# A change to a kernel

A Trainium2 kernel in raw Bass. Each change is traced through the code before it is run; then its result is given, and at the end why.

## The inputs

From the reference program:

~~~python
kernel_name = 'mk_perceiver_d1_seqx_r4_75b70d'
~~~

The reference program's inputs, by name, type and shape:

~~~text
x: float32 [2, 256, 512]
ctx_2048: float32 [2, 4096, 512]
mask_BxSx4224_bf0: bool [2, 256, 1056]
L0_xattn_wq: float32 [512, 512]
L0_xattn_wk: float32 [512, 512]
L0_xattn_wv: float32 [512, 512]
L0_xattn_wo: float32 [512, 512]
L0_attn_wq: float32 [512, 512]
L0_attn_wk: float32 [512, 512]
L0_attn_wv: float32 [512, 512]
L0_attn_wo: float32 [512, 512]
L0_attn_fq1_w: float32 [32, 32]
L0_attn_fq1_b: float32 [32]
L0_attn_fq2_w: float32 [32, 32]
L0_attn_fq2_b: float32 [32]
L0_attn_fk1_w: float32 [32, 32]
L0_attn_fk1_b: float32 [32]
L0_attn_fk2_w: float32 [32, 32]
L0_attn_fk2_b: float32 [32]
L0_attn_norm_w: float32 [32]
L0_ffn_w_gate: float32 [2048, 512]
L0_ffn_w_up: float32 [2048, 512]
L0_ffn_w_down: float32 [512, 2048]
~~~

## The kernel

This version passes the check below. Parts that the changes do not touch are left out, as marked.

~~~python
import concourse.bass as bass
from concourse import mybir
from contextlib import ExitStack
import numpy as np
B, L, D = 2, 256, 512
KV = 4096
HEADS, DK = 16, 32
FF = 2048
P = 128
QT = L // P
T4 = B * QT
DC = D // P
CH = 512
KT = CH // P
# ... lines 15 to 17 left out
LN_EPS = 1e-5
Q_EPS = 1e-5
RMS_EPS = 1e-5
XSCALE = float(D) ** -0.5
LSCALE = float(DK) ** -0.5
# ... lines 23 to 28 stand in the diff
                    w_gate, w_up, w_down, out):
    fp32 = mybir.dt.float32
    f32r = mybir.dt.float32r
    bf16 = mybir.dt.bfloat16
# ... lines 33 to 43 left out
    with es:
        def sb(name, shape, dt):
            return es.enter_context(nc.sbuf_tensor(name, shape, dt))
        def sem(name):
            return es.enter_context(nc.semaphore(name))
# ... lines 49 to 51 left out
        def raw(ap):
            return ap.bitcast(fp32)
        Q_SLOT, KN_SLOT, VN_SLOT, HT_SLOT, W0_SLOT, W1_SLOT = range(6)
        qT = slot(Q_SLOT)
        knT = slot(KN_SLOT)
        vn = slot(VN_SLOT)
        hT = slot(HT_SLOT)
        w0 = slot(W0_SLOT)
        w1 = slot(W1_SLOT)
        kT = slot(HT_SLOT)
        vbuf = [slot(KN_SLOT), slot(VN_SLOT)]
        pT = [w0[0][:, :, 0:256], w0[1][:, :, 0:256]]
        x_sb = sb("x_sb", [P, T4, D], fp32)
        stage = sb("stage", [P, 2, KT, D], fp32)
        wst = sb("wst", [P, 4, 4 * D], fp32)
        acc = sb("acc", [P, T4, D], fp32)
# ... lines 68 to 78 stand in the diff
        mv = sb("mv", [P, T4, 2], fp32)
        vare = sb("vare", [P, T4], fp32)
        rstd = sb("rstd", [P, T4], fp32)
        mhalf = sb("mhalf", [P, T4], fp32)
        nmc = sb("nmc", [P, QT], fp32)
        nmax = sb("nmax", [P, B, 2, QT], fp32)
        mbias = sb("mbias", [P, QT], fp32)
        mdiff = sb("mdiff", [P, 2, QT], fp32)
        alpha = sb("alpha", [P, 2, QT], fp32)
        rsum = sb("rsum", [P, 2, QT], fp32)
        lsum = sb("lsum", [P, B, QT], fp32)
        lres = sb("lres", [P, B, QT], fp32)
        asum = sb("asum", [P, UNITS], fp32)
        wmean = sb("wmean", [P, 3], fp32)
        wtot = sb("wtot", [P, 3], fp32)
        thr = sb("thr", [P, 2, 3], fp32)
# ... lines 95 to 100 stand in the diff
        amax = sb("amax", [P, T4], fp32)
        qsc = sb("qsc", [P, T4], fp32)
        rsc = sb("rsc", [P, T4], fp32)
        zmax = sb("zmax", [P, 4, T4], fp32)
        ps = es.enter_context(nc.psum_tensor("ps", [P, 8, 512], fp32))
        half = [ps[:, 0:4, :], ps[:, 4:8, :]]
        S = ps[:, 4:6, :]
        PV = ps[:, 6:8, :]
        TPb = ps[:, 0:2, :].rearrange("p a (k q) -> p (a k) q", q=256)
        def bank16(n):
            return ps[:, n:n + 2, :].rearrange("p a n -> p (a n)").bitcast(bf16)
        consts_loaded = sem("consts_loaded")
        x_loaded = [sem(f"x_loaded{n}") for n in range(T4)]
        small_loaded = sem("small_loaded")
        w_loaded = [sem(f"w_loaded{n}") for n in range(4)]
# ... lines 116 to 124 left out
        full = sem("full")
        hi_done = sem("hi_done")
        lo_done = sem("lo_done")
# ... lines 128 to 153 left out
        acc_done = sem("acc_done")
        lrec = sem("lrec")
        a_norm = sem("a_norm")
        x_upd = sem("x_upd")
# ... lines 158 to 169 stand in the diff
        ls_lo = sem("ls_lo")
        lo_full = sem("lo_full")
        o_copied = sem("o_copied")
        o_sq = sem("o_sq")
        ss_full = sem("ss_full")
        o_root = sem("o_root")
        o_rec = sem("o_rec")
        o_norm = sem("o_norm")
        o_hi = sem("o_hi")
        o_lo = sem("o_lo")
        q_amax = sem("q_amax")
# ... lines 181 to 207 left out
        XSRC = [wst[:, n, :].rearrange("p (t d) -> p t d", t=4) for n in range(4)]
        h_sb = acc
        T, PA, PB, PX, U = "transpose", "product, transposed", "product", "product into x", "unit"
        R1 = [(T, XSRC[0], None, w0),
              (T, h_sb, None, hT),
              (T, XSRC[1], None, w1),
              (PA, w0, hT, qT),
              (T, XSRC[2], None, w0),
              (PA, w1, hT, knT),
              (PB, hT, w0, vn),
              (T, XSRC[3], None, w1)]
        R2 = [(T, XSRC[0], None, qT),
              (U, 10, None, None),
              (T, acc, None, kT),
              (T, XSRC[1], None, knT),
              (T, XSRC[2], None, w0),
              (PX, kT, w1, None),
              (U, 11, None, None),
# ... lines 226 to 240 stand in the diff
            return sum(1 if r[0] == U else 4 for r in ROUNDS[:n])
        def splits_before(n):
            return sum(4 for r in ROUNDS[:n] if r[0] in (T, PA, PB))
        def xupds_before(n):
            return sum(4 for r in ROUNDS[:n] if r[0] == PX)
        def banks_free(pe, n, m):
            if n >= 2:
                kind, unit = ROUNDS[n - 2][:2]
                if kind == U:
                    pe.wait_ge(ffn_ev, unit + 1)
                elif kind == PX:
                    pe.wait_ge(x_upd, xupds_before(n - 2) + m + 1)
                else:
                    pe.wait_ge(lo_done, splits_before(n - 2) + m + 1)
        def split(pe, n):
            pe.wait_ge(lo_done, splits_before(n + 1))
        def round_pe(pe, n, tile_ready=None):
            kind, a, b, _ = ROUNDS[n]
            dst = half[n % 2]
            if kind == U:
                banks_free(pe, n, 3)
                for blk in range(16):
                    last = nc.tensor.transpose(bank16(4 * (n % 2))[:, blk * P:(blk + 1) * P],
                                               tern[:, a % 2, blk * P:(blk + 1) * P], identb[:, :])
                last.then_inc(full, 1)
            elif kind == T and tile_ready is not None:
                done, before = tile_ready
                for t in range(T4):
                    pe.wait_ge(done, before + t + 1)
                    for c in range(DC):
                        if t == 0:
                            banks_free(pe, n, c)
                        last = nc.tensor.transpose(dst[:, c, t * P:(t + 1) * P], a[:, t, c * P:(c + 1) * P], ident)
                        if t == T4 - 1:
                            last.then_inc(full, 1)
            elif kind == T:
                for c in range(DC):
                    banks_free(pe, n, c)
                    for t in range(4):
                        last = nc.tensor.transpose(dst[:, c, t * P:(t + 1) * P], a[:, t, c * P:(c + 1) * P],
                                                   ident)
                    last.then_inc(full, 1)
            else:
                for m in range(4):
                    banks_free(pe, n, m)
                    for c in range(DC):
                        for j, (u, v) in enumerate(((0, 0), (0, 1), (1, 0))):
                            last = nc.tensor.matmul(dst[:, m, :], a[u][:, c, m * P:(m + 1) * P], b[v][:, c, :],
                                                    start=(c == 0 and j == 0), stop=(c == DC - 1 and j == 2))
                    last.then_inc(full, 1)
        def round_act(act, n):
            kind, a, _, dst = ROUNDS[n]
            if kind == PX:
                return
            if kind == U:
                act.wait_ge(full, fulls_before(n) + 1)
                nc.scalar.activation(wt8[:, a, :], bank16(4 * (n % 2)), ACT.Copy, saturate=False).then_inc(ffn_ev, 1)
                return
            for m in range(4):
                act.wait_ge(full, fulls_before(n) + m + 1)
                nc.scalar.copy(dst[0][:, m, :], half[n % 2][:, m, :]).then_inc(hi_done, 1)
        def round_dve(dve, n):
            kind, _, _, dst = ROUNDS[n]
            if kind in (U, PX):
                return
            for m in range(4):
                dve.wait_ge(hi_done, splits_before(n) + m + 1)
                nc.vector.tensor_tensor(dst[1][:, m, :], half[n % 2][:, m, :], raw(dst[0][:, m, :]), ALU.subtract)\
                    .then_inc(lo_done, 1)
# ... lines 310 to 313 left out
        def layer_norm(dve, which, n=None, done=None):
            def normalise(t):
                dve.wait_ge(ln_rs, T4 * which + t + 1)
                nc.vector.tensor_scalar(h_sb[:, t, :], x_sb[:, t, :], mv[:, t, 0:1], rstd[:, t:t + 1],
                                        ALU.subtract, ALU.mult).then_inc(h_ready, 1)
            for t in range(T4):
                if which == 0:
                    dve.wait_ge(x_loaded[t], 16)
                else:
                    dve.wait_ge(full, fulls_before(n) + t + 1)
                    nc.vector.tensor_tensor(x_sb[:, t, :], x_sb[:, t, :], half[n % 2][:, t, :], ALU.add).then_inc(x_upd, 1)
                    dve.wait_ge(x_upd, T4 * (which - 1) + t + 1)
                nc.vector.bn_stats(bn[:, t, :], x_sb[:, t, :]).then_inc(ln_bn, 1)
                dve.wait_ge(ln_bn, T4 * which + t + 1)
                nc.vector.bn_aggr(mv[:, t, :], bn[:, t, :]).then_inc(ln_mv, 1)
                dve.wait_ge(ln_mv, T4 * which + t + 1)
                nc.vector.tensor_scalar(vare[:, t:t + 1], mv[:, t, 1:2], LN_EPS, None, ALU.add).then_inc(ln_ve, 1)
                if t:
                    normalise(t - 1)
            normalise(T4 - 1)
# ... lines 334 to 349 left out
        def butterfly(eng, t, s, lo, hi, done):
            w = 8 >> s
            src, dst = ((Y0[t % 2], Y1), (Y1, Y0[t % 2]))[s % 2]
            src = src.rearrange("p (a two w n) -> p a two w n", two=2, w=w, n=P)[:, :, :, :, lo:hi]
            dst = dst.rearrange("p (a two w n) -> p a two w n", two=2, w=w, n=P)[:, :, :, :, lo:hi]
            eng.tensor_tensor(dst[:, :, 0, :, :], src[:, :, 0, :, :], src[:, :, 1, :, :], ALU.add).then_inc(done, 1)
            eng.tensor_tensor(dst[:, :, 1, :, :], src[:, :, 0, :, :], src[:, :, 1, :, :], ALU.subtract).then_inc(done, 1)
        @block.sync
        def _(sp):
            for t in range(T4):
                sp.dma_start(x_sb[:, t, :], x_v[:, t, :]).then_inc(x_loaded[t], 16)
            for n, w in enumerate((xwq, xwk, xwv, xwo)):
                sp.dma_start(XSRC[n], w.rearrange("(t p) d -> p t d", p=P)).then_inc(w_loaded[n], 16)
                if n == 0:
                    sp.dma_start(cst[:, :], consts).then_inc(consts_loaded, 16)
# ... lines 365 to 370 left out
            def load_unit(j):
                if j < 4:
                    sp.wait_ge(full, fulls_before((1, 3, 5, 8)[j]))
                else:
                    sp.wait_ge(ffn_tern, j - 3)
                sp.dma_start(wst[:, j % 4, :].rearrange("p (t h) -> p t h", h=unit_v[j].shape[2]), unit_v[j])\
                    .then_inc(w_loaded[j % 4], 16)
# ... lines 378 to 387 left out
            for n, w in enumerate((awq, awk, awv, awo)):
                sp.wait_ge(ffn_tern, 9 + n)
                sp.dma_start(XSRC[n], w.rearrange("(t p) d -> p t d", p=P)).then_inc(w_loaded[n], 16)
# ... lines 391 to 395 left out
        def _(pool):
            nc.gpsimd.memset(fwn[:, :, :], 0.0).then_inc(pool_init, 1)
# ... lines 398 to 401 left out
            for f, (w, bias) in enumerate(((fq1_w, fq1_b), (fq2_w, fq2_b), (fk1_w, fk1_b), (fk2_w, fk2_b))):
                for m in range(4):
                    pool.dma_start(fwn[32 * m:32 * m + 32, f, 32 * m:32 * m + 32], w).then_inc(small_loaded, 16)
                    pool.dma_start(fb[32 * m:32 * m + 32, f:f + 1], bias.rearrange("(p a) -> p a", a=1))\
                        .then_inc(small_loaded, 16)
            for m in range(4):
                pool.dma_start(nwc[32 * m:32 * m + 32, :], norm_w.rearrange("(p a) -> p a", a=1)).then_inc(small_loaded, 16)
            def value_low(k, par):
                pool.wait_ge(v_hi, k + 1)
                nc.gpsimd.tensor_tensor(vbuf[par][1], stage[:, par, :, :], raw(vbuf[par][0]), ALU.subtract)\
                    .then_inc(v_lo, 1)
            with pool.Fori(0, B * CPB // 2) as i:
# ... lines 414 to 419 stand in the diff
                    if s == 0:
                        pool.wait_ge(y_copied, t + 1)
                    if 4 * t + s:
                        pool.wait_ge(bfly_p, 2 * (4 * t + s))
                    butterfly(nc.gpsimd, t, s, VCOLS, P, bfly_p)
        @block.tensor
        def _(pe):
            pe.wait_ge(consts_loaded, 16)
            for n in range(N1):
                if n in (0, 2, 4, 7):
                    pe.wait_ge(w_loaded[(0, 2, 4, 7).index(n)], 16)
                if n in (3, 5, 6):
                    split(pe, {3: 1, 5: 2, 6: 4}[n])
                round_pe(pe, n, tile_ready=(h_ready, 0) if n == 1 else None)
            PASS = ((0, 0), (0, 1), (1, 0))
# ... lines 435 to 478 left out
            def totals(n):
                pe.wait_ge(pool_init, 3)
                pe.wait_ge(ffn_abs, 4 * (n + 1))
                nc.tensor.matmul(ps[:, 4, 0:UNITS], ones[:, :], asum[:, :], start=True, stop=True).then_inc(ffn_tot, 1)
# ... lines 483 to 527 left out
            step(1, 15, 1, last_chunk=True, unit=9)
            pe.wait_ge(pT_lo, NSTEP)
            pe.wait_ge(acc_done, NSTEP - 1)
            pe.wait_ge(v_lo, B * CPB)
            weigh(vbuf[1], KT, 0)
# ... lines 533 to 602 stand in the diff
                    last = nc.tensor.transpose(bank16(0)[:, c * 512 + t * P:c * 512 + (t + 1) * P],
                                               hq[:, t, c * P:(c + 1) * P], identb[:, :])
            last.then_inc(hqT_full, 1)
            pe.wait_ge(diag_ready, T4)
            for t in range(T4):
                last = nc.tensor.matmul(ps[:, 2, t * P:(t + 1) * P], ones[:, :], probs[:, 1, t * P:(t + 1) * P],
# ... lines 609 to 647 left out
        def _(act):
            for n in range(N1):
                round_act(act, n)
            def magnitudes(j, place, loaded, spare=0):
                act.wait_ge(w_loaded[place], loaded)
# ... lines 653 to 658 left out
            def value_high(k, par, load, waited):
                act.wait_ge(ctx_loaded[par], load)
                act.wait_ge(pv_done, waited)
                nc.scalar.copy(vbuf[par][0], stage[:, par, :, :]).then_inc(v_hi, 1)
            def softmax(g, par, n):
                act.wait_ge(bias_ready, g + 1)
                for q in range(QT):
                    last = nc.scalar.activation(probs[:, q, 0:n], S[:, q, 0:n], ACT.Exp, bias=mbias[:, q:q + 1],
                                                scale=XSCALE, accum_out=rsum[:, par, q:q + 1])
                last.then_inc(probs_ready, 1)
                act.wait_ge(diff_ready, g + 1)
                nc.scalar.activation(alpha[:, par, :], mdiff[:, par, :], ACT.Exp, scale=XSCALE).then_inc(alpha_ready, 1)
            def keys_high(k):
                act.wait_ge(kT_full, k + 1)
                for s in range(2):
                    nc.scalar.copy(kT[0][:, 2 * s:2 * s + 2, :], half[0][:, 2 * s:2 * s + 2, :]).then_inc(kT_hi, 1)
            def probs_high(g, kts):
                act.wait_ge(pT_full, g + 1)
                nc.scalar.copy(pT[0][:, 0:kts, :], TPb[:, 0:kts, :]).then_inc(pT_hi, 1)
# ... lines 678 to 713 left out
            step(11, 1, 96, 12, unit=6, mags=(10, 2, 64))
            step(12, 0, 112, 13, unit=7, mags=(11, 3, 64))
            step(13, 1, 112, 14)
            step(14, 0, 128, 15, unit=8)
# ... lines 718 to 758 stand in the diff
            act.wait_ge(rb_full, 1)
            nc.scalar.copy(rb, ps[:, 2, :]).then_inc(rb_done, 1)
            for i in range(FC):
                act.wait_ge(g_scaled, i + 1)
                nc.scalar.activation(stage[:, 1, i % 4, :], gsc[:, i % 4, :], ACT.Silu).then_inc(g_act, 1)
            def transform_in(t):
# ... lines 765 to 769 left out
                nc.scalar.copy(Y0[t % 2], half[0].rearrange("p a n -> p (a n)")).then_inc(y_copied, 1)
            transform_in(0)
            for t in range(T4):
# ... lines 773 to 780 left out
                nc.scalar.copy(zT, bank16(4).rearrange("p (i n) -> p i n", i=FC)).then_inc(zT_done, 1)
        @block.vector
        def _(dve):
# ... lines 784 to 786 left out
            nc.vector.tensor_copy(identb[:, :], ident).then_inc(inits, 1)
# ... lines 788 to 791 left out
            nc.vector.memset(epsc[:, :], RMS_EPS).then_inc(inits, 1)
            nc.vector.memset(rndc[:, :], ROUND).then_inc(inits, 1)
            dve.wait_ge(full, fulls_before(2))
            nc.vector.memset(acc[:, :, :], 0.0).then_inc(inits, 1)
            dve.wait_ge(inits, 7)
            def thresholds(n):
# ... lines 798 to 801 left out
                nc.vector.tensor_scalar(wmean[:, :], wtot[:, :], 1.0 / (FF * D), Q_EPS, ALU.mult, ALU.max).then_inc(ffn_mean, 1)
                dve.wait_ge(ffn_mean, n + 1)
                nc.vector.tensor_scalar(thr[:, 0, :], wmean[:, :], 0.5, None, ALU.mult).then_inc(ffn_thr, 1)
                nc.vector.tensor_scalar(thr[:, 1, :], wmean[:, :], -0.5, None, ALU.mult).then_inc(ffn_thr, 1)
# ... lines 806 to 817 left out
            def running_max(b, g, par, old, n):
# ... lines 819 to 823 left out
                nc.vector.tensor_scalar(mbias[:, :], nmax[:, b, par, :], XSCALE, None, ALU.mult).then_inc(bias_ready, 1)
# ... lines 825 to 832 left out
            def accumulate(b, g, par):
                dve.wait_ge(alpha_ready, g + 1)
                nc.vector.tensor_tensor(lsum[:, b, :], lsum[:, b, :], alpha[:, par, :], ALU.mult).then_inc(lscaled, 1)
                dve.wait_ge(lscaled, 2 * g + 1)
                nc.vector.tensor_tensor(lsum[:, b, :], lsum[:, b, :], rsum[:, par, :], ALU.add).then_inc(lscaled, 1)
# ... lines 838 to 857 left out
            def normalise(b):
                nc.vector.reciprocal(lres[:, b, :], lsum[:, b, :]).then_inc(lrec, 1)
# ... lines 860 to 878 left out
            def running_max_(b, g, par, old, n):
# ... lines 880 to 884 left out
                nc.vector.tensor_scalar(mbias[:, :], nmax[:, b, par, :], XSCALE, None, ALU.mult).then_inc(bias_ready, 1)
# ... lines 886 to 900 left out
            normalise(0)
            step(1, 14, 0, unit=(8, 2, 0, 0))
            step(1, 15, 1, more=False, unit=(9, 2, 1, 1))
            ternary(10, 2, 2, 0)
# ... lines 905 to 953 stand in the diff
            nc.vector.tensor_scalar(rsc[:, :], amax[:, :], Q_EPS, 1.0 / QB, ALU.max, ALU.mult).then_inc(q_clip, 1)
            dve.wait_ge(q_clip, 1)
            nc.vector.reciprocal(qsc[:, :], rsc[:, :]).then_inc(q_rec, 1)
            dve.wait_ge(q_rec, 1)
            for t in range(T4):
                nc.vector.tensor_scalar(h_sb[:, t, :], h_sb[:, t, :], qsc[:, t:t + 1], ROUND, ALU.mult, ALU.add).then_inc(q_rnd, 1)
            for t in range(T4):
                dve.wait_ge(q_rnd, t + 1)
                nc.vector.tensor_scalar(hq[:, t, :], h_sb[:, t, :], ROUND, QB - 1, ALU.subtract, ALU.min).then_inc(hq_ready, 1)
            for t in range(T4):
                nc.vector.tensor_scalar(probs[:, 1, t * P:(t + 1) * P], ident, rsc[:, t:t + 1], wmean[:, 0:1], ALU.mult,
                                        ALU.mult).then_inc(diag_ready, 1)
            dve.wait_ge(rb_done, 1)
            for i in range(FC + 1):
                if i < FC:
# ... lines 969 to 971 left out
                    nc.vector.tensor_tensor(gsc[:, i % 4, :], ps[:, 2 * (i % 4), :], rb, ALU.mult).then_inc(g_scaled, 1)
# ... lines 973 to 977 left out
            nc.vector.tensor_scalar(zmax[:, 3, :], rsc[:, :], wmean[:, 1:2], float(FF) ** -0.5, ALU.mult, ALU.mult).then_inc(z_t, 1)
            dve.wait_ge(z_t, 1)
            def finish(t):
                dve.wait_ge(dn_full, t + 1)
                nc.vector.scalar_tensor_tensor(out=x_sb[:, t, :], in0=ps[:, 6 + t % 2, :], scalar=zmax[:, 1, t:t + 1],
                                               in1=x_sb[:, t, :], op0=ALU.mult, op1=ALU.add).then_inc(y_out, 1)
            for t in range(T4):
# ... lines 985 to 997 left out
                nc.vector.reciprocal(zmax[:, 2, t:t + 1], zmax[:, 1, t:t + 1]).then_inc(z_amax, 1)
# ... lines 999 to 1001 left out
                nc.vector.tensor_scalar(zmax[:, 1, t:t + 1], zmax[:, 1, t:t + 1], wmean[:, 2:3], 1.0 / QB, ALU.mult, ALU.mult)\
# ... lines 1003 to 1008 left out
                nc.vector.tensor_scalar(zq, Y0[t % 2], ROUND, QB - 1, ALU.subtract, ALU.min).then_inc(z_ready, 1)
            finish(T4 - 1)
_INS = ["x", "ctx_2048", "L0_xattn_wq", "L0_xattn_wk", "L0_xattn_wv", "L0_xattn_wo",
        "L0_attn_wq", "L0_attn_wk", "L0_attn_wv", "L0_attn_wo", "L0_attn_fq1_w", "L0_attn_fq1_b", "L0_attn_fq2_w",
        "L0_attn_fq2_b", "L0_attn_fk1_w", "L0_attn_fk1_b", "L0_attn_fk2_w", "L0_attn_fk2_b", "L0_attn_norm_w",
        "L0_ffn_w_gate", "L0_ffn_w_up", "L0_ffn_w_down"]
def constants():
    n = np.arange(P)
# ... lines 1017 to 1026 stand in the diff
    nc = bacc.Bacc("TRN2", target_bir_lowering=False, num_devices=1)
    arrays, args = {}, []
    given = [(n, np.ascontiguousarray(inputs[n])) for n in _INS]
    given.insert(2, ("consts", constants()))
    for name, a in given:
        arrays[f"in_{name}"] = a
        args.append(nc.dram_tensor(f"in_{name}", a.shape, mybir.dt.from_np(a.dtype), kind="ExternalInput").ap())
    o = nc.dram_tensor("out_x", (B, L, D), mybir.dt.float32, kind="ExternalOutput").ap()
# ... lines 1035 to 1037 left out
~~~

## The check

Each version is built for the chip and then run in the instruction-level simulator with its race detector on. The run must end, and the outputs must be finite and agree with the reference within bounds. A version can fail by a data race, a semaphore race, a deadlock, NaN or inf, wrong values, a read of memory that it has not written, or a refusal by the build. The simulator fills memory that was never written with NaN and refuses most reads of bytes that still belong to an earlier tile.

## Change 1, to the kernel above

~~~diff
--- before.py
+++ after.py
@@ -23,6 +23,7 @@
 QB = 128.0
 ROUND = 12582912.0
 LOWEST = -3.0e38
+CW = 7 * P + 2 * HEADS - DC
 UNITS = 12
 def perceiver_layer(nc, x, ctx, consts, xwq, xwk, xwv, xwo, awq, awk, awv, awo,
                     fq1_w, fq1_b, fq2_w, fq2_b, fk1_w, fk1_b, fk2_w, fk2_b, norm_w,
@@ -68,11 +69,12 @@
         probs = sb("probs", [P, QT, CH], fp32)
         wt8 = sb("wt8", [P, UNITS, 4 * D], fp8)
         tern = sb("tern", [P, 2, 4 * D], bf16)
-        cst = sb("cst", [P, 6 * P], fp32)
+        cst = sb("cst", [P, CW], fp32)
         ident = cst[:, 0:P]
         hada = cst[:, P:2 * P]
-        smask = cst[:, 2 * P:5 * P]
-        heads = cst[:, 5 * P:6 * P]
+        smask = cst[:, 2 * P:3 * P]
+        spread = cst[0:HEADS, 3 * P:7 * P]
+        gather = cst[:, 7 * P:CW]
         identb = sb("identb", [P, P], bf16)
         ones = sb("ones", [P, P], fp32)
         bn = sb("bn", [P, T4, 6], fp32)
@@ -95,6 +97,7 @@
         epsc = sb("epsc", [P, 1], fp32)
         rndc = sb("rndc", [P, 1], fp32)
         fb = sb("fb", [P, 4], fp32)
+        fbs = sb("fbs", [P, 1], fp32)
         nwc = sb("nwc", [P, 1], fp32)
         fwn = sb("fwn", [P, 4, P], fp32)
         fwT = sb("fwT", [P, 2, 4, P], f32r)
@@ -158,12 +161,21 @@
         fw_full = sem("fw_full")
         fw_hi = sem("fw_hi")
         fw_lo = sem("fw_lo")
-        f1_full = sem("f1_full")
-        f2_full = sem("f2_full")
-        f1_done = sem("f1_done")
-        f_prod = sem("f_prod")
-        f_hi = sem("f_hi")
-        f_lo = sem("f_lo")
+        fq_full = sem("fq_full")
+        fk_full = sem("fk_full")
+        fq_bias = sem("fq_bias")
+        fk_bias = sem("fk_bias")
+        q_prod = sem("q_prod")
+        k_prod = sem("k_prod")
+        qm_zero = sem("qm_zero")
+        qm_hi = sem("qm_hi")
+        qm_lo = sem("qm_lo")
+        k_hi = sem("k_hi")
+        k_lo = sem("k_lo")
+        bias_scaled = sem("bias_scaled")
+        table = sem("table")
+        bc_full = sem("bc_full")
+        ls_off = sem("ls_off")
         ls_full = sem("ls_full")
         ls_mask = sem("ls_mask")
         ls_hi = sem("ls_hi")
@@ -226,15 +238,24 @@
               (T, h_sb, None, hT),
               (PB, hT, w0, vn),
               (PA, qT, hT, w0),
-              (PA, knT, hT, w1),
-              (T, XSRC[3], None, knT)]
-        R3 = [(PX, qT, knT, None)]
+              (PA, knT, hT, w1)]
+        R3 = [(T, XSRC[3], None, w0),
+              (PX, None, w0, None)]
         Q1T, K1T, V1 = w0, w1, vn
-        smT = [[p[:, :, 0:3 * P] for p in w] for w in (w0, w1)]
+        K2T = w1
+        Qm = qT
+        smT = [[p[:, 0:3, :] for p in w] for w in (knT, hT)]
+        BLOCKS = ((0, 0), (1, 1), (0, 1))
+        f1q, f1k, prodQ, prodK = (stage[:, 0, r, :].rearrange("p (a n) -> p a n", a=2) for r in range(4))
+        masked = stage[:, 1, :, :].rearrange("p (a b) n -> p a b n", a=2)
         osq = wst[:, 0, :].rearrange("p (e n) -> p e n", e=4)
-        ort = wst[:, 1, :].rearrange("p (e n) -> p e n", e=4)
-        orc = wst[:, 2, :].rearrange("p (e n) -> p e n", e=4)
-        Q2T, K2T = qT, hT
+        ort = wst[0:HEADS, 1, 0:B * L].rearrange("p (b n) -> p b n", b=B)
+        orr = wst[0:HEADS, 1, B * L:2 * B * L].rearrange("p (b n) -> p b n", b=B)
+        onorm = wst[:, 2, :].rearrange("p (e n) -> p e n", e=4)
+        def o_part(b, h, v):
+            if b == 0:
+                return (knT, hT)[h][v][:, 3, :].rearrange("p (e n) -> p e n", e=2)
+            return qT[v][:, 2 * h:2 * h + 2, 0:L]
         ROUNDS = R1 + R2 + R3
         N1, N2 = len(R1), len(R1) + len(R2)
         def fulls_before(n):
@@ -414,6 +435,34 @@
                 for s in range(2):
                     value_low(2 * i + s, s)
             inverse_root(pool, 1)
+            pool.wait_ge(full, fulls_before(N2 - 1))
+            for v in range(2):
+                nc.gpsimd.memset(Qm[v], 0.0).then_inc(qm_zero, 1)
+            pool.wait_ge(qm_zero, 2)
+            def maps_split(u):
+                b, e = u // 4, u % 4
+                cols = slice(b * L, (b + 1) * L)
+                pool.wait_ge(k_prod, u + 1)
+                nc.gpsimd.tensor_copy(K2T[0][:, e, cols], prodK[:, u % 2, :]).then_inc(k_hi, 1)
+                pool.wait_ge(k_hi, u + 1)
+                nc.gpsimd.tensor_tensor(K2T[1][:, e, cols], prodK[:, u % 2, :], raw(K2T[0][:, e, cols]), ALU.subtract)\
+                    .then_inc(k_lo, 1)
+                pool.wait_ge(qm_hi, u + 1)
+                for m in range(4):
+                    rows = slice(32 * m, 32 * m + 32)
+                    place = slice(u % 2 * L, (u % 2 + 1) * L)
+                    last = nc.gpsimd.tensor_tensor(Qm[1][rows, m, place], prodQ[rows, u % 2, :], raw(Qm[0][rows, m, place]),
+                                                   ALU.subtract)
+                last.then_inc(qm_lo, 1)
+            maps_split(0)
+            maps_split(1)
+            for u in range(7):
+                if u < 6:
+                    maps_split(u + 2)
+                b, e = u // 4, u % 4
+                pool.wait_ge(o_copied, u + 1)
+                nc.gpsimd.tensor_tensor(osq[:, e, b * L:(b + 1) * L], acc[:, e, b * L:(b + 1) * L],
+                                        acc[:, e, b * L:(b + 1) * L], ALU.mult).then_inc(o_sq, 1)
             inverse_root(pool, 2)
             for t in range(T4):
                 for s in range(4):
@@ -533,70 +582,123 @@
             pe.wait_ge(ffn_ev, 10)
             for n in range(N1, N2):
                 kind, r = ROUNDS[n][0], n - N1
-                if r in (0, 3, 4, 11):
-                    pe.wait_ge(w_loaded[(0, 3, 4, 11).index(r)], 16 * 5)
+                if r in (0, 3, 4):
+                    pe.wait_ge(w_loaded[(0, 3, 4).index(r)], 16 * 5)
                 if kind == U:
                     pe.wait_ge(ffn_tern, ROUNDS[n][1] + 1)
                 if r in (5, 8):
                     split(pe, N1 + {5: 2, 8: 7}[r])
+                if r == 8:
+                    pe.wait_ge(fw_lo, 1)
                 round_pe(pe, n, tile_ready={2: (a_norm, 0), 7: (h_ready, T4)}.get(r))
-            pe.wait_ge(small_loaded, 16 * 36)
-            split(pe, N2 - 2)
-            for f in range(4):
-                last = nc.tensor.transpose(ps[:, 0, f * P:(f + 1) * P], fwn[:, f, :], ident)
-            last.then_inc(fw_full, 1)
-            pe.wait_ge(fw_lo, 1)
-            split(pe, N2 - 1)
-            for s, src in enumerate((Q1T, K1T)):
-                if s:
-                    pe.wait_ge(f_prod, 4)
-                for e in range(4):
+                if r == 6:
+                    pe.wait_ge(small_loaded, 16 * 36)
+                    for f in range(4):
+                        last = nc.tensor.transpose(ps[:, 2, f * P:(f + 1) * P], fwn[:, f, :], ident)
+                    last.then_inc(fw_full, 1)
+            def feature_maps(u):
+                b, e = u // 4, u % 4
+                for s, (src, ready, done) in enumerate(((Q1T, q_prod, fq_full), (K1T, k_prod, fk_full))):
+                    if u:
+                        pe.wait_ge(ready, u)
+                    elif s:
+                        split(pe, N2 - 1)
+                    else:
+                        split(pe, N2 - 2)
                     for f in range(2):
-                        for j, (u, v) in enumerate(PASS):
-                            last = nc.tensor.matmul(ps[:, 4 * f + e, :], fwT[:, u, 2 * s + f, :], src[v][:, e, :],
-                                                    start=(j == 0), stop=(j == 2))
-                        last.then_inc((f1_full, f2_full)[f], 1)
-            pe.wait_ge(f_lo, 2)
-            pe.wait_ge(f_prod, 8)
+                        for j, (p, q) in enumerate(PASS):
+                            last = nc.tensor.matmul(ps[:, 6 + s, f * L:(f + 1) * L], fwT[:, p, 2 * s + f, :],
+                                                    src[q][:, e, b * L:(b + 1) * L], start=(j == 0), stop=(j == 2))
+                    last.then_inc(done, 1)
             def lin_scores(u):
-                e, b = u // 2, u % 2
-                if u >= 1:
+                b, e = u // 4, u % 4
+                pe.wait_ge(k_lo, u + 1)
+                pe.wait_ge(qm_lo, u + 1)
+                if u:
                     pe.wait_ge(ls_mask, u)
-                for m in range(4):
-                    rows = slice(32 * m, 32 * m + 32)
-                    for t in range(2):
-                        for j, (p, q) in enumerate(PASS):
-                            last = nc.tensor.matmul(ps[:, m, 256 * t:256 + 128 * t],
-                                                    K2T[p][rows, e, b * L + t * P:b * L + (t + 1) * P],
-                                                    Q2T[q][rows, e, b * L + t * P:(b + 1) * L],
-                                                    start=(j == 0), stop=(j == 2), tile_position=(32 * m, 0))
+                    pe.wait_ge(ls_lo, 2 * u - 1)
+                for n, (kt, qt) in enumerate(BLOCKS):
+                    for j, (p, q) in enumerate(PASS):
+                        last = nc.tensor.matmul(ps[:, n, :], K2T[p][:, e, b * L + kt * P:b * L + (kt + 1) * P],
+                                                Qm[q][:, :, u % 2 * L + qt * P:u % 2 * L + (qt + 1) * P],
+                                                start=(j == 0), stop=(j == 2))
                 last.then_inc(ls_full, 1)
             def lin_out(u):
-                e, b = u // 2, u % 2
-                pe.wait_ge(ls_lo, u + 1)
-                if u >= 2:
-                    pe.wait_ge(o_copied, u - 1)
+                b, e = u // 4, u % 4
+                pe.wait_ge(ls_lo, 2 * u + 2)
+                if u:
+                    pe.wait_ge(o_copied, u)
                 cols = slice(e * P, (e + 1) * P)
-                for m in range(4):
-                    dst = ps[:, 4 + 2 * (u % 2) + m // 2, (m % 2) * L:(m % 2 + 1) * L]
-                    for j, (p, q) in enumerate(PASS):
-                        nc.tensor.matmul(dst, V1[p][:, 2 * b, cols], smT[u % 2][q][:, m, 0:2 * P], start=(j == 0), stop=False)
-                    for j, (p, q) in enumerate(PASS):
-                        last = nc.tensor.matmul(dst[:, P:2 * P], V1[p][:, 2 * b + 1, cols], smT[u % 2][q][:, m, 2 * P:3 * P],
-                                                start=False, stop=(j == 2))
+                for bank, terms in ((4, ((0, 0),)), (5, ((0, 2), (1, 1)))):
+                    for i, (kt, n) in enumerate(terms):
+                        for j, (p, q) in enumerate(PASS):
+                            last = nc.tensor.matmul(ps[:, bank, :], V1[p][:, 2 * b + kt, cols], smT[u % 2][q][:, n, :],
+                                                    start=(i == 0 and j == 0), stop=(i == len(terms) - 1 and j == 2))
                 last.then_inc(lo_full, 1)
+            def sum_squares(u):
+                b, e = u // 4, u % 4
+                pe.wait_ge(o_sq, u + 1)
+                if u == 4:
+                    pe.wait_ge(o_norm, 2)
+                nc.tensor.matmul(ps[0:HEADS, 3, 0:L], gather[:, DC * (3 - e):DC * (3 - e) + HEADS],
+                                 osq[:, e, b * L:(b + 1) * L], start=(e == 0), stop=(e == 3)).then_inc(ss_full, 1)
+            def spread_root(b, h, bank):
+                pe.wait_ge(o_rec, b + 1)
+                for e in (2 * h, 2 * h + 1):
+                    last = nc.tensor.matmul(ps[:, bank, e % 2 * L:(e % 2 + 1) * L], spread[:, e * P:(e + 1) * P], orr[:, b, :],
+                                            start=True, stop=True)
+                last.then_inc(bc_full, 1)
+            def transpose_out_weight(h):
+                for c in (2 * h, 2 * h + 1):
+                    if h:
+                        pe.wait_ge(lo_done, splits_before(N2) + c - 1)
+                    for t in range(4):
+                        last = nc.tensor.transpose(ps[:, 6 + c % 2, t * P:(t + 1) * P], XSRC[3][:, t, c * P:(c + 1) * P], ident)
+                    last.then_inc(full, 1)
+            def out_product(m):
+                b, q0 = m // QT, m % QT * P
+                for c in range(DC):
+                    for j, (u, v) in enumerate(PASS):
+                        last = nc.tensor.matmul(ps[:, m, :], o_part(b, c // 2, u)[:, c % 2, q0:q0 + P], w0[v][:, c, :],
+                                                start=(c == 0 and j == 0), stop=(c == DC - 1 and j == 2))
+                last.then_inc(full, 1)
+            feature_maps(0)
+            feature_maps(1)
             lin_scores(0)
             for u in range(8):
+                if u < 6:
+                    feature_maps(u + 2)
+                if u == 6:
+                    pe.wait_ge(w_loaded[3], 16 * 5)
+                    pe.wait_ge(q_prod, 8)
+                    pe.wait_ge(k_prod, 8)
+                    transpose_out_weight(0)
+                if u == 7:
+                    transpose_out_weight(1)
+                    for v in (4, 5):
+                        sum_squares(v)
                 if u < 7:
                     lin_scores(u + 1)
+                if 1 <= u < 5:
+                    sum_squares(u - 1)
+                if u in (5, 6):
+                    if u == 6:
+                        pe.wait_ge(o_norm, 1)
+                    spread_root(0, u - 5, 3)
                 lin_out(u)
+            sum_squares(6)
             pe.wait_ge(ls_mask, 8)
-            for e in range(4):
-                pe.wait_ge(o_sq, e + 1)
-                nc.tensor.matmul(ps[:, e, :], heads, osq[:, e, :], start=True, stop=True).then_inc(ss_full, 1)
+            pe.wait_ge(ls_lo, 16)
+            pe.wait_ge(o_lo, 2)
+            split(pe, N2)
+            out_product(0)
+            sum_squares(7)
+            out_product(1)
+            for h in range(2):
+                spread_root(1, h, 6 + h)
             pe.wait_ge(o_lo, 4)
-            pe.wait_ge(o_copied, 8)
-            round_pe(pe, N2)
+            out_product(2)
+            out_product(3)
             pe.wait_ge(hq_ready, T4)
             for c in range(DC):
                 for t in range(T4):
@@ -718,41 +820,77 @@
             step(15, 1, 128, 16, more=False, unit=9)
             for n in range(N1, N2):
                 round_act(act, n)
-            act.wait_ge(fw_full, 1)
-            nc.scalar.copy(fwT[:, 0, :, :], ps[:, 0, :].rearrange("p (f n) -> p f n", f=4)).then_inc(fw_hi, 1)
-            for s in range(2):
-                dst = (Q2T, K2T)[s]
-                for e in range(4):
-                    act.wait_ge(f1_full, 4 * s + e + 1)
-                    if s:
-                        act.wait_ge(f_prod, e + 1)
-                    nc.scalar.activation(stage[:, 0, e, :], ps[:, e, :], ACT.Identity, bias=fb[:, 2 * s:2 * s + 1])\
-                        .then_inc(f1_done, 1)
-                act.wait_ge(f_prod, 4 * s + 4)
-                nc.scalar.copy(dst[0], stage[:, 1, :, :]).then_inc(f_hi, 1)
+                if ROUNDS[n][:2] == (U, 11):
+                    act.wait_ge(fw_full, 1)
+                    nc.scalar.copy(fwT[:, 0, :, :], ps[:, 2, :].rearrange("p (f n) -> p f n", f=4)).then_inc(fw_hi, 1)
+            def maps_bias(u):
+                for src, dst, bias, scale, given, used, done in (
+                        (6, f1q, fbs[:, 0:1], LSCALE, fq_full, q_prod, fq_bias), (7, f1k, fb[:, 2:3], 1.0, fk_full, k_prod, fk_bias)):
+                    act.wait_ge(given, u + 1)
+                    if u >= 2:
+                        act.wait_ge(used, u - 1)
+                    nc.scalar.activation(dst[:, u % 2, :], ps[:, src, 0:L], ACT.Identity, bias=bias, scale=scale)\
+                        .then_inc(done, 1)
+            def queries_high(u):
+                act.wait_ge(q_prod, u + 1)
+                if u >= 2:
+                    act.wait_ge(ls_full, u - 1)
+                for m in range(4):
+                    rows = slice(32 * m, 32 * m + 32)
+                    last = nc.scalar.copy(Qm[0][rows, m, u % 2 * L:(u % 2 + 1) * L], prodQ[rows, u % 2, :])
+                last.then_inc(qm_hi, 1)
+            def scores_high(u):
+                act.wait_ge(ls_full, u + 1)
+                if u >= 2:
+                    act.wait_ge(lo_full, u - 1)
+                nc.scalar.copy(smT[u % 2][0][:, 2, :], ps[:, 2, :]).then_inc(ls_off, 1)
+                act.wait_ge(ls_mask, u + 1)
+                nc.scalar.copy(smT[u % 2][0][:, 0:2, :], masked[:, u % 2, :, :]).then_inc(ls_hi, 1)
             def out_copy(u):
-                e, b = u // 2, u % 2
+                b, e = u // 4, u % 4
                 act.wait_ge(lo_full, u + 1)
                 for m in range(4):
                     rows = slice(32 * m, 32 * m + 32)
-                    last = nc.scalar.copy(acc[rows, e, b * L:(b + 1) * L],
-                                          ps[rows, 4 + 2 * (u % 2) + m // 2, (m % 2) * L:(m % 2 + 1) * L])
+                    last = nc.scalar.copy(acc[rows, e, b * L:(b + 1) * L].rearrange("p (a n) -> p a n", a=2),
+                                          ps[rows, 4:6, m * P:(m + 1) * P])
                 last.then_inc(o_copied, 1)
-                if b:
-                    act.wait_ge(o_copied, u + 1)
-                    nc.scalar.activation(osq[:, e, :], acc[:, e, :], ACT.Square).then_inc(o_sq, 1)
+            def root(b):
+                act.wait_ge(ss_full, 4 * b + 4)
+                nc.scalar.activation(ort[:, b, :], ps[0:HEADS, 3, 0:L], ACT.Sqrt, scale=1.0 / DK, bias=epsc[0:HEADS, 0:1])\
+                    .then_inc(o_root, 1)
+            def out_high(b, h):
+                act.wait_ge(o_norm, 2 * b + h + 1)
+                nc.scalar.copy(o_part(b, h, 0), onorm[:, 2 * h:2 * h + 2, b * L:(b + 1) * L]).then_inc(o_hi, 1)
+            nc.scalar.activation(ort[:, 1, 0:1], epsc[0:HEADS, 0:1], ACT.Sqrt).then_inc(table, 1)
+            act.wait_ge(table, 1)
+            act.wait_ge(bias_scaled, 1)
+            maps_bias(0)
+            act.wait_ge(qm_zero, 2)
+            queries_high(0)
+            maps_bias(1)
+            queries_high(1)
+            scores_high(0)
             for u in range(8):
-                act.wait_ge(ls_mask, u + 1)
-                nc.scalar.copy(smT[u % 2][0], stage[:, u % 2, :, 0:3 * P]).then_inc(ls_hi, 1)
-                if u:
-                    out_copy(u - 1)
-            out_copy(7)
-            for e in range(4):
-                act.wait_ge(ss_full, e + 1)
-                nc.scalar.activation(ort[:, e, :], ps[:, e, :], ACT.Sqrt, scale=1.0 / DK, bias=epsc[:, 0:1]).then_inc(o_root, 1)
-            for e in range(4):
-                act.wait_ge(o_norm, e + 1)
-                nc.scalar.copy(qT[0][:, e, :], orc[:, e, :]).then_inc(o_hi, 1)
+                if u < 6:
+                    maps_bias(u + 2)
+                    queries_high(u + 2)
+                if u >= 6:
+                    for c in (2 * u - 12, 2 * u - 11):
+                        act.wait_ge(full, fulls_before(N2) + c + 1)
+                        nc.scalar.copy(w0[0][:, c, :], ps[:, 6 + c % 2, :]).then_inc(hi_done, 1)
+                if u < 7:
+                    scores_high(u + 1)
+                if u == 4:
+                    root(0)
+                if u >= 6:
+                    out_high(0, u - 6)
+                out_copy(u)
+                if u == 7:
+                    act.wait_ge(o_copied, 8)
+                    nc.scalar.activation(osq[:, 3, L:2 * L], acc[:, 3, L:2 * L], ACT.Square).then_inc(o_sq, 1)
+            root(1)
+            for h in range(2):
+                out_high(1, h)
             act.wait_ge(hqT_full, 1)
             act.wait_ge(hq_ready, T4)
             nc.scalar.copy(hqT, bank16(0).rearrange("p (c n) -> p c n", c=DC)).then_inc(hqT_done, 1)
@@ -905,49 +1043,75 @@
             ternary(11, 2, 3, 1)
             accumulate(B - 1, NSTEP - 1, 1)
             normalise(1)
+            dve.wait_ge(small_loaded, 16 * 36)
+            nc.vector.tensor_scalar(fbs[:, :], fb[:, 0:1], LSCALE, None, ALU.mult).then_inc(bias_scaled, 1)
             for n in range(N1, N2):
                 round_dve(dve, n)
                 if ROUNDS[n][0] == PX:
                     layer_norm(dve, 1, n)
-            dve.wait_ge(fw_hi, 1)
-            nc.vector.tensor_tensor(fwT[:, 1, :, :], ps[:, 0, :].rearrange("p (f n) -> p f n", f=4), raw(fwT[:, 0, :, :]),
-                                    ALU.subtract).then_inc(fw_lo, 1)
-            for s in range(2):
-                dst = (Q2T, K2T)[s]
-                if s:
-                    dve.wait_ge(f_hi, 1)
-                for e in range(4):
-                    dve.wait_ge(f1_done, 4 * s + e + 1)
-                    dve.wait_ge(f2_full, 4 * s + e + 1)
-                    if s and e == 0:
-                        dve.wait_ge(f_lo, 1)
-                    nc.vector.scalar_tensor_tensor(out=stage[:, 1, e, :], in0=ps[:, 4 + e, :],
-                                                   scalar=fb[:, 2 * s + 1:2 * s + 2], in1=stage[:, 0, e, :],
-                                                   op0=ALU.add, op1=ALU.mult).then_inc(f_prod, 1)
-                dve.wait_ge(f_hi, s + 1)
-                nc.vector.tensor_tensor(dst[1], stage[:, 1, :, :], raw(dst[0]), ALU.subtract).then_inc(f_lo, 1)
-            dve.wait_ge(f_lo, 2)
+                    dve.wait_ge(fw_hi, 1)
+                    nc.vector.tensor_tensor(fwT[:, 1, :, :], ps[:, 2, :].rearrange("p (f n) -> p f n", f=4),
+                                            raw(fwT[:, 0, :, :]), ALU.subtract).then_inc(fw_lo, 1)
+            def maps_product(u):
+                for src, f1, bias, dst, given, used, done in (
+                        (6, f1q, 1, prodQ, fq_bias, qm_lo, q_prod), (7, f1k, 3, prodK, fk_bias, k_lo, k_prod)):
+                    dve.wait_ge(given, u + 1)
+                    if u >= 2:
+                        dve.wait_ge(used, u - 1)
+                    nc.vector.scalar_tensor_tensor(out=dst[:, u % 2, :], in0=ps[:, src, L:2 * L], scalar=fb[:, bias:bias + 1],
+                                                   in1=f1[:, u % 2, :], op0=ALU.add, op1=ALU.mult).then_inc(done, 1)
+            def mask_scores(u):
+                dve.wait_ge(ls_full, u + 1)
+                nc.vector.tensor_tensor(masked[:, u % 2, :, :].rearrange("p a (m n) -> p (a m) n", n=P),
+                                        ps[:, 0:2, :].rearrange("p a (m n) -> p (a m) n", n=P),
+                                        smask.unsqueeze(1).to_broadcast([P, 8, P]), ALU.mult).then_inc(ls_mask, 1)
+            def scores_low(u):
+                dve.wait_ge(ls_off, u + 1)
+                nc.vector.tensor_tensor(smT[u % 2][1][:, 2, :], ps[:, 2, :], raw(smT[u % 2][0][:, 2, :]), ALU.subtract)\
+                    .then_inc(ls_lo, 1)
+                dve.wait_ge(ls_hi, u + 1)
+                nc.vector.tensor_tensor(smT[u % 2][1][:, 0:2, :], masked[:, u % 2, :, :], raw(smT[u % 2][0][:, 0:2, :]),
+                                        ALU.subtract).then_inc(ls_lo, 1)
+            def inverse(b):
+                dve.wait_ge(o_root, b + 1)
+                nc.vector.reciprocal(orr[:, b, :], ort[:, b, :]).then_inc(o_rec, 1)
+            def out_norm(b, h, bank):
+                dve.wait_ge(bc_full, 2 * b + h + 1)
+                nc.vector.scalar_tensor_tensor(out=onorm[:, 2 * h:2 * h + 2, b * L:(b + 1) * L],
+                                               in0=acc[:, 2 * h:2 * h + 2, b * L:(b + 1) * L], scalar=nwc[:, 0:1],
+                                               in1=ps[:, bank, :].rearrange("p (e n) -> p e n", e=2),
+                                               op0=ALU.mult, op1=ALU.mult).then_inc(o_norm, 1)
+            def out_low(b, h):
+                dve.wait_ge(o_hi, 2 * b + h + 1)
+                nc.vector.tensor_tensor(o_part(b, h, 1), onorm[:, 2 * h:2 * h + 2, b * L:(b + 1) * L], raw(o_part(b, h, 0)),
+                                        ALU.subtract).then_inc(o_lo, 1)
+            maps_product(0)
+            maps_product(1)
+            mask_scores(0)
+            scores_low(0)
             for u in range(8):
-                dve.wait_ge(ls_full, u + 1)
-                nc.vector.tensor_tensor(stage[:, u % 2, :, 0:3 * P], half[0][:, :, 0:3 * P],
-                                        smask.unsqueeze(1).to_broadcast([P, 4, 3 * P]), ALU.mult).then_inc(ls_mask, 1)
-                if u >= 2:
-                    dve.wait_ge(lo_full, u - 1)
-                dve.wait_ge(ls_hi, u + 1)
-                nc.vector.tensor_tensor(smT[u % 2][1], stage[:, u % 2, :, 0:3 * P], raw(smT[u % 2][0]), ALU.subtract)\
-                    .then_inc(ls_lo, 1)
-            for e in range(4):
-                dve.wait_ge(o_root, e + 1)
-                nc.vector.reciprocal(orc[:, e, :], ort[:, e, :]).then_inc(o_rec, 1)
-                dve.wait_ge(o_rec, e + 1)
-                nc.vector.scalar_tensor_tensor(out=orc[:, e, :], in0=acc[:, e, :], scalar=nwc[:, 0:1], in1=orc[:, e, :],
-                                               op0=ALU.mult, op1=ALU.mult).then_inc(o_norm, 1)
-                if e:
-                    dve.wait_ge(o_hi, e)
-                    nc.vector.tensor_tensor(qT[1][:, e - 1, :], orc[:, e - 1, :], raw(qT[0][:, e - 1, :]), ALU.subtract).then_inc(o_lo, 1)
-            dve.wait_ge(o_hi, 4)
-            nc.vector.tensor_tensor(qT[1][:, 3, :], orc[:, 3, :], raw(qT[0][:, 3, :]), ALU.subtract).then_inc(o_lo, 1)
-            layer_norm(dve, 2, N2)
+                if u < 6:
+                    maps_product(u + 2)
+                if u < 7:
+                    mask_scores(u + 1)
+                if u >= 6:
+                    for c in (2 * u - 12, 2 * u - 11):
+                        dve.wait_ge(hi_done, splits_before(N2) + c + 1)
+                        nc.vector.tensor_tensor(w0[1][:, c, :], ps[:, 6 + c % 2, :], raw(w0[0][:, c, :]), ALU.subtract)\
+                            .then_inc(lo_done, 1)
+                if u < 7:
+                    scores_low(u + 1)
+                if u == 4:
+                    inverse(0)
+                if u in (5, 6):
+                    out_norm(0, u - 5, 3)
+                if u >= 6:
+                    out_low(0, u - 6)
+            inverse(1)
+            for h in range(2):
+                out_norm(1, h, 6 + h)
+                out_low(1, h)
+            layer_norm(dve, 2, N2 + 1)
             dve.wait_ge(h_ready, 3 * T4)
             nc.vector.tensor_reduce(amax[:, :], h_sb[:, :, :], AX.X, ALU.max, apply_absolute_value=True).then_inc(q_amax, 1)
             dve.wait_ge(q_amax, 1)
@@ -1017,10 +1181,12 @@
     had = np.ones((1, 1), np.float32)
     while had.shape[0] < P:
         had = np.block([[had, had], [had, -had]])
-    causal = np.where(n[:, None] <= n[None, :], LSCALE, 0.0)
-    full = np.full((P, P), LSCALE)
-    head = (n[:, None] // DK == n[None, :] // DK).astype(np.float32)
-    return np.concatenate([np.eye(P), had, causal, full, causal, head], axis=1).astype(np.float32)
+    causal = n[:, None] <= n[None, :]
+    spread = np.zeros((P, DC * P))
+    spread[:HEADS] = np.arange(HEADS)[:, None] == (np.arange(DC)[:, None] * DC + n[None, :] // DK).reshape(1, -1)
+    gather = np.zeros((P, 2 * HEADS - DC))
+    gather[n, HEADS - DC + n // DK] = 1.0
+    return np.concatenate([np.eye(P), had, causal, spread, gather], axis=1).astype(np.float32)
 def kernel(**inputs):
     import concourse.bacc as bacc
     from concourse.bass_utils import run_bass_kernel_spmd as run
~~~

### Trace

1. Hunks in order.
   - `CW` is added. `cst` becomes [P, 924], with a single `smask`, a 16-row `spread` and a `gather`. `fbs` is added.
   - The old `f1_*`, `f2_*`, `f_*` semaphores go. `q_prod`, `k_prod`, `qm_*`, `k_hi`, `k_lo`, `bc_full`, `ls_off` and others arrive.
   - R2 loses its last T round. R3 becomes T into `w0`, then PX. `Qm = qT`, `K2T = w1`, and `smT` lies in `knT`/`hT`. `osq`, `ort`, `orr` and `onorm` lie in `wst` places 0 to 2.
   - Pool gets the `Qm` memsets, `maps_split`, and squares for u = 0..6 on `o_sq`.
   - PE gets the weight transposes in bank 2, feature maps in banks 6/7, scores in 0..2, output in 4/5, sums in 3, and out products in 0..3.
   - ACT gets bias, high halves, copies, roots and one square for u = 7, also on `o_sq`.
   - DVE gets products, masks, low halves and norms, then `layer_norm(dve, 2, N2 + 1)`.
   - `constants()` is rebuilt.

2. Constants. The width is 128+128+128+512+28 = 924, and CW = 896+32-4 = 924. `gather` sets column 12+n//32. The slice for e starts at 4(3-e), so a head lands at 12+m-12+4e = 4e+m, inside 0..15. `spread` gives 4e+n//32 on the same rows. The indices agree. LSCALE leaves the mask and enters through `scale=LSCALE` with `fbs`, which is written by `bias_scaled`; ACT waits on that semaphore. Closed.

3. Rounds. R2 now has 11 entries, so N1 = 8 and N2 = 19. r=6 is n=14 in half 0, and it uses banks 0 and 1 for the bf16 unit. The weight transposes go to bank 2 after `banks_free(pe, 14, 3)`, so round 12 has been evacuated. DVE makes `fw_lo` after the PX layer norm, and r=8 (n=16, half 0) waits on it. Could PE at r=7 need DVE while DVE waits for `fw_hi`? The `h_ready` increments come before that wait, and PE issued `fw_full` before r=7. No cycle.

4. Feature maps. Bank 6 waits for `split(pe, N2 - 2)`, that is, round 17 in half 1. Bank 7 waits through round 18. For u=1, PE waits `q_prod` ≥ 1 and `k_prod` ≥ 1. ACT reads columns 0:256, and DVE reads 256:512 only after `fq_bias` ≥ u+1, so the two never read one bank together. `K2T` overlays `K1T`: Pool writes slice (e,b) only after `k_prod` u+1, which follows PE's read of it.

5. `Qm`. Pool waits `full` ≥ fulls_before(18), so round 17, the last reader of `qT`, is done. The memset precedes ACT's writes by `qm_zero` ≥ 2. For u=2, ACT waits `ls_full` ≥ 1 before reusing half 0, and Pool's low half waits `qm_hi` ≥ 3. For u=7 the waits are `ls_full` ≥ 6 and `qm_hi` ≥ 8. Four separate 32-row copies fill a block diagonal, and the zeros in the other blocks survive.

6. Scores. `lin_scores(1)` waits `ls_mask` ≥ 1 and `ls_lo` ≥ 1; the first low increment of u=0 is the bank-2 one. For u=7 the wait is `ls_lo` ≥ 13 = 2·6+1, again the bank-2 one. ACT's read of bank 2 precedes DVE's through `ls_off`. `smT` reuse at u=2 waits `lo_full` ≥ 1, and DVE follows through `ls_off`/`ls_hi`. The tiles occupy rows 0:3 of `knT`/`hT`, leaving row 3 for `o_part(0,...)`. Closed.

7. Is there a cycle in the pipeline? At u=0, PE needs `q_prod` 2 and `k_prod` 2. DVE's `maps_product(2)` needs `qm_lo` 1, which Pool gives in `maps_split(0)`. ACT's `queries_high(2)` needs `ls_full` 1, already issued by PE. Pool then waits `o_copied` 1, from `lin_out(0)`. At u=5, DVE's `out_norm(0,0,3)` needs `spread_root` at PE u=5, which needs `inverse(0)` at DVE u=4. At u=7, `sum_squares(4)` needs `o_norm` 2, from DVE u=6, whose spread PE issued at u=6. It progresses.

8. Banks 6/7 and 0..3 late. The out-weight transposes wait `q_prod` 8 and `k_prod` 8. c=2 waits the c=0 split and c=3 the c=1 split. `out_product(0)` waits `ls_mask` 8, `ls_lo` 16, `o_lo` 2 and `split(pe, N2)`. The spreads into 6/7 follow that same split. `out_product(3)` uses bank 3 after `o_lo` 4, beyond `root(1)`. The layer norm reads `half[(20)%2]` = half 0 with `full` at fulls_before(20)+t+1, matching the four products.

9. `o_sq`. Pool: `pool.wait_ge(o_copied, u + 1)`, then `.then_inc(o_sq, 1)` for u=0..6, which makes seven increments. ACT: after `act.wait_ge(o_copied, 8)`, the square of `acc[:, 3, L:2 * L]` also does `.then_inc(o_sq, 1)`. PE: `pe.wait_ge(o_sq, u + 1)`. Can ACT's increment stand in for one of Pool's?
   - Waits for 5 and 6 stand before `lin_out(7)` in PE's queue. ACT's square needs `o_copied` 8, hence `lo_full` 8, hence `lin_out(7)`. Those waits are met by Pool alone.
   - `sum_squares(6)` stands after `lin_out(7)` and waits `o_sq` ≥ 7. At that point Pool may have posted 6, with square 6 still in flight after `o_copied` 7. ACT can copy unit 7, square it and post. The count is 7 without `osq[:, 2, L:2L]` written.

10. Does anything else order Pool's square 6 before ACT's square? ACT's waits in its u=7 trip are `full`, `o_norm` 2, `lo_full` 8 and `o_copied` 8. `o_norm` 2 rests on `ss_full` 4, so on squares 0..3. `full` rests on PE, whose latest `o_sq` wait before `lin_out(7)` is 6. Pool's seventh square feeds none of them. PE's other waits before `sum_squares(6)` include none that implies it. So 7 can be met by two different sets of increments. The wait for 8 in `sum_squares(7)` needs all of them and is sound. Timing probably favours Pool, since ACT also has copies and `out_high(0, 1)` to do, but timing is not an order.

11. Remaining places. `ort[:, 1, 0:1]` is written by the table warm-up, ordered by `table`, and rewritten by `root(1)`. `o_part(1,...)` reuses `qT` after `o_norm` 3, behind all score matmuls. `out_high` and `out_low` are chained by `o_hi`. Whether the builder takes a Pool memset on the f32r view is not settled by the printed lines; the Trainium skill does not say.

12. Weighing. Banks, slots and counts close, and no cycle appears. The one fault is `o_sq`, shared by Pool and ACT without mutual order, with `sum_squares(6)` waiting for 7. The possible stale read of `osq` is its consequence, and on the likely schedule the values would even be right. The forecast is that the race detector reports a semaphore race on `o_sq`.

Verdict before the run: it fails with a semaphore race (chance of passing: 12 in 100).

### Result

The version was refused by the build.

~~~text
AssertionError: memset: ap has dtype dt.float32r, which MEMSET cannot write (the compiler back end fails NEFF generation with NCC_IXCG864, an ISA check); memset a float32 bitcast of the access pattern instead, ap.bitcast(dt.float32), which fills it with the constant's float32 bits (a float32r matmul truncates the low 12 mantissa bits of whatever the tile holds)
  line 1201, in kernel: perceiver_layer(nc, *args, o)
  line 416, in perceiver_layer: @block.gpsimd
  line 440, in _: nc.gpsimd.memset(Qm[v], 0.0).then_inc(qm_zero, 1)
~~~

## Trying a fix

The message, at line 440, refuses the Pool memset of `Qm[v]` because its dtype is float32r, which MEMSET cannot write. `Qm = qT` names a float32r slot, and the change adds `nc.gpsimd.memset(Qm[v], 0.0)` without a cast. Step 11 left this open. The repair has to write the same bytes as fp32, which `raw` provides; the other printed memsets name fp32 tiles. The refusal comes before any run, so the fault of steps 9 and 10 stays hidden: ACT's increment of `o_sq` is ordered neither after `sum_squares(6)`'s wait for 7 nor after Pool's seventh increment. A wait for 7 on ACT before its square puts its increment after all seven of Pool's. Pool's seventh needs only `o_copied` 7, posted earlier by ACT, so no cycle arises.

~~~diff
--- before.py
+++ after.py
@@ -438,5 +438,5 @@
             pool.wait_ge(full, fulls_before(N2 - 1))
             for v in range(2):
-                nc.gpsimd.memset(Qm[v], 0.0).then_inc(qm_zero, 1)
+                nc.gpsimd.memset(raw(Qm[v]), 0.0).then_inc(qm_zero, 1)
             pool.wait_ge(qm_zero, 2)
             def maps_split(u):
@@ -888,4 +888,5 @@
                 if u == 7:
                     act.wait_ge(o_copied, 8)
+                    act.wait_ge(o_sq, 7)
                     nc.scalar.activation(osq[:, 3, L:2 * L], acc[:, 3, L:2 * L], ACT.Square).then_inc(o_sq, 1)
             root(1)
~~~

The fp32 view covers the same bytes, and zero has the same bits in both dtypes, so the build should accept the memset. With ACT held until `o_sq` reaches 7, the seventh increment can only be Pool's, and the total stays 8. The new wait adds no cycle. What remains is whatever the refusal hid beyond `o_sq`: another build rule, or a race in lines that have never run. Chance of passing: 77 in 100.

The patched version failed with a data race.

~~~text
RaceCondition: Serialization hazard (Pool instruction with Q7 core 2 reading SBUF partitions 32-47 then Pool instruction with Q7 core 0 reading SBUF partitions 32-47): the earlier instruction is Pool instruction #72 and engine Pool is only synchronized with Pool instructions through #71 when the current instruction issues; two Q7 cores both reading, or both writing, the same 16 SBUF partitions at the same time can corrupt data and hang the Pool engine (seen on trn2 hardware). Make the Pool engine wait for the earlier instruction's completion before it issues the current one.
Earlier instruction:
I-228 :  PL TensorTensor wait:S[k_hi]>=1 out=[dt.float32r@arena_set+22528:[[24576, 128], [1, 256]]] in=[dt.float32@stage_set+1536:[[4096, 128], [1, 256]], dt.float32@arena_set+20480:[[24576, 128], [1, 256]]] op=AluOpType.subtract  update:S[k_lo]++1
Current instruction:
[cut]
~~~

### A second try, on top of the first

The first try's two faults no longer show: the version builds and runs, and a data race that the refusal hid now appears. The message, cut before its second instruction, pairs the K low subtraction, which posts `k_lo`, with a Pool read of partitions 32-47 by core 0. In `maps_split` that fits the subtraction over `rows` with m=1. The K instruction starts at partition 0, so core 2 serves 32-47; the row instruction starts at 32, so core 0 does. `qm_hi` does not order Pool's own K subtraction, so a wait on `k_lo` must stand before the row loop. The same slip runs the other way: row subtractions precede the next full-height copy or square, and `k_prod` covers `qm_lo` only two units back. A wait on `qm_lo` at the end of `maps_split` closes that.

~~~diff
--- before.py
+++ after.py
@@ -449,4 +449,5 @@
                     .then_inc(k_lo, 1)
                 pool.wait_ge(qm_hi, u + 1)
+                pool.wait_ge(k_lo, u + 1)
                 for m in range(4):
                     rows = slice(32 * m, 32 * m + 32)
@@ -455,4 +456,5 @@
                                                    ALU.subtract)
                 last.then_inc(qm_lo, 1)
+                pool.wait_ge(qm_lo, u + 1)
             maps_split(0)
             maps_split(1)
~~~

Each switch between full-height and 32-row Pool work now waits for the earlier kind to complete. The four row instructions use cores 0 and 1 on disjoint partitions, so they need no wait among themselves. Both semaphores are raised by Pool alone, one count per unit, before the waits, so no cycle or ambiguous count appears. A further hidden race on other engines, or a wrong value, remains possible, since the run stopped at the first hazard. Chance of passing: 80 in 100.

The patched version passed the check.

The patch cures the reported faults for the check: the version builds, and the run ends clean with the Pool waits in place. The patched version was not run on a chip. The second try speaks of two faults that no longer show, but the `o_sq` race had never been reported: the build refused the first version, and the next run stopped at a Pool hazard in `maps_split`. No run tested the `o_sq` wait, the `k_lo` wait or the closing `qm_lo` wait alone. Pool's full-height and 32-row instructions no longer overlap, and ACT's square now waits for Pool's seventh; a semaphore of its own for that square would avoid the latter.

## Why change 1 failed

MEMSET cannot write a float32r access pattern; a float32 bitcast of it can be filled instead. The rule comes from the message. Before the change the printed memsets had fp32 targets, and high halves were read through `raw`. Zero has the same bits in both dtypes, so the repair loses nothing. The assertion fires while `perceiver_layer` is being built, before any semaphore or schedule matters.

The data race that the next run reported has another rule. In a Pool compute instruction the Q7 cores are counted from the operand's start partition, and, as the Trainium skill states in "GPSIMD Engine Reference", consecutive Pool instructions are not a barrier between cores. A full-height instruction and a 32-row one that starts at partition 32 or above therefore give the same partitions to different cores, and need a completion wait between them in either order.

On a chip. The build refuses this version, so no program exists and nothing reaches a chip.

On a chip. The build refuses this version, so no program exists and nothing reaches a chip.

The trace in hindsight. Step 11 reached the right line and dropped it: whether the builder takes "a Pool memset on the f32r view is not settled by the printed lines". The legality of a new operand was left there, though `raw` existed for this type. Step 5 used the memset for its ordering by `qm_zero` and for the zeros it leaves, and did not check its dtype. Step 12 then called `o_sq` the one fault and forecast a run-time race, although a build refusal precedes any run; the forecast was wrong in kind.

Steps 9 and 10 hold by the code: ACT's increment is ordered neither after the wait for 7 nor after Pool's seventh. No run shows that race by itself, because the first patch closed it together with the memset.

Step 5 also followed `qm_hi` into the row subtractions without asking which Pool cores serve the rows, and so missed the hazard that the next run reported. The single increment on the last of the four row writes drew no report in the patched version.

To carry over. When a change adds a memset, check the dtype of the access pattern given to it; a float32r one is refused at build, ahead of any race. When two Pool compute instructions read, or write, the same partitions from different start partitions, as full-height work and a block of rows that starts later do, look for an order by completion between them.
